# Attention phase: the low-part subtractions of the split q and k moved from the vector engine to GpSimd, with the related waits re-cut

A Trainium2 kernel in raw Bass, reviewed for correctness before it was run.

## The reference

~~~python
import numpy as np
import jax
import jax.numpy as jnp
def _softmax(x, axis=-1):
    return jax.nn.softmax(x, axis=axis)
def _gelu(x):
    return jax.nn.gelu(x, approximate=True)
def _silu(x):
    return jax.nn.silu(x)
def _sigmoid(x):
    return jax.nn.sigmoid(x)
def _layernorm(x, axis=-1, eps=1e-05):
    m = jnp.mean(x, axis=axis, keepdims=True)
    v = jnp.var(x, axis=axis, keepdims=True)
    return (x - m) / jnp.sqrt(v + eps)
def _scatter_add(tgt, idx, src, axis=0):
    return tgt.at[idx].add(src)
def _segment_sum(src, seg, n):
    return jax.ops.segment_sum(src, seg, n)
kernel_name = 'mk_seq_preln_d1_jaxref_r8_865fb7'
def setup_inputs(seed: int=0):
    np.random.seed(seed)
    _w = jnp.asarray
    def _L0_attn_setup():
        import jax, jax.numpy as jnp
        import numpy as np
        from jax import lax
        B, S, H = (2, 256, 256)
        NH, NKV, HD = (32, 8, 64)
        NG = NH // NKV
        THETA = 500000.0
        GATE_NORM = 16.0
        def _rope_cos_sin(seq_len, dtype):
            inv_freq = 1.0 / THETA ** (jnp.arange(0, HD, 2, dtype=jnp.float32) / HD)
            freqs = jnp.arange(seq_len, dtype=jnp.float32)[:, None] * inv_freq[None, :]
            emb = jnp.concatenate([freqs, freqs], axis=-1)
            return (jnp.cos(emb).astype(dtype), jnp.sin(emb).astype(dtype))
        def _rotate_half(x):
            x1, x2 = jnp.split(x, 2, axis=-1)
            return jnp.concatenate([-x2, x1], axis=-1)
        def _apply_rope(x, cos, sin):
            return x * cos[None, None] + _rotate_half(x) * sin[None, None]
        def _teacher(hs, wq, wk, wv, wo):
            b, s, _ = hs.shape
            q = (hs @ wq.T).reshape(b, s, NH, HD).transpose(0, 2, 1, 3)
            k = (hs @ wk.T).reshape(b, s, NKV, HD).transpose(0, 2, 1, 3)
            v = (hs @ wv.T).reshape(b, s, NKV, HD).transpose(0, 2, 1, 3)
            k = jnp.repeat(k, NG, axis=1)
            v = jnp.repeat(v, NG, axis=1)
            cos, sin = _rope_cos_sin(s, hs.dtype)
            q = _apply_rope(q, cos, sin)
            k = _apply_rope(k, cos, sin)
            scores = jnp.einsum('bhqd,bhkd->bhqk', q, k) / jnp.sqrt(jnp.float32(HD)).astype(hs.dtype)
            causal = jnp.tril(jnp.ones((s, s), dtype=bool))
            scores = jnp.where(causal[None, None], scores, jnp.finfo(scores.dtype).min)
            probs = jax.nn.softmax(scores, axis=-1)
            o = jnp.einsum('bhqk,bhkd->bhqd', probs, v)
            o = o.transpose(0, 2, 1, 3).reshape(b, s, NH * HD)
            return o @ wo.T
        def _gla_scan(q, k, v, g):
            b = q.shape[0]
            to_scan = lambda x: x.transpose(1, 0, 2, 3)
            S0 = jnp.zeros((b, NH, HD, HD), q.dtype)
            def step(Sstate, x):
                qt, kt, vt, gt = x
                Sstate = Sstate * jnp.exp(gt)[..., None] + kt[..., :, None] * vt[..., None, :]
                ot = jnp.einsum('bhk,bhkv->bhv', qt, Sstate)
                return (Sstate, ot)
            _, o = lax.scan(step, S0, (to_scan(q), to_scan(k), to_scan(v), to_scan(g)))
            return o.transpose(1, 0, 2, 3)
        def _student(hs, wq_s, wk_s, wv_s, wo_s):
            b, s, _ = hs.shape
            q = (hs @ wq_s.T).reshape(b, s, NH, HD)
            k = (hs @ wk_s.T).reshape(b, s, NKV, HD)
            v = (hs @ wv_s.T).reshape(b, s, NKV, HD)
            g = k
            k = jnp.repeat(k, NG, axis=2)
            v = jnp.repeat(v, NG, axis=2)
            g = jnp.repeat(g, NG, axis=2)
            q = jax.nn.softmax(q.astype(jnp.float32), axis=-1).astype(v.dtype)
            k = jax.nn.softmax(k.astype(jnp.float32), axis=-1).astype(v.dtype)
            g = (jax.nn.log_sigmoid(g.astype(jnp.float32)) / GATE_NORM).astype(v.dtype)
            o = _gla_scan(q, k, v, g)
            o = o.reshape(b, s, NH * HD)
            return o @ wo_s.T
        def _reference_tuple_inner(hidden_states, wq, wk, wv, wo, wq_s, wk_s, wv_s, wo_s):
            o_teacher = lax.stop_gradient(_teacher(hidden_states, wq, wk, wv, wo))
            o_student = _student(hidden_states, wq_s, wk_s, wv_s, wo_s)
            return (o_teacher, o_student)
        key = jax.random.key(seed)
        ks = jax.random.split(key, 9)
        s = 0.02
        return {'hidden_states': jax.random.normal(ks[0], (B, S, H), jnp.float32), 'wq': jax.random.normal(ks[1], (NH * HD, H), jnp.float32) * s, 'wk': jax.random.normal(ks[2], (NKV * HD, H), jnp.float32) * s, 'wv': jax.random.normal(ks[3], (NKV * HD, H), jnp.float32) * s, 'wo': jax.random.normal(ks[4], (H, NH * HD), jnp.float32) * s, 'wq_s': jax.random.normal(ks[5], (NH * HD, H), jnp.float32) * s, 'wk_s': jax.random.normal(ks[6], (NKV * HD, H), jnp.float32) * s, 'wv_s': jax.random.normal(ks[7], (NKV * HD, H), jnp.float32) * s, 'wo_s': jax.random.normal(ks[8], (H, NH * HD), jnp.float32) * s}
    _L0_attn_in = _L0_attn_setup()
    def _L0_ffn_setup():
        import jax, jax.numpy as jnp
        import numpy as np
        NUM_EXPERTS = 8
        TOP_K = 2
        EMB = 256
        MLP = 512
        B, S = (4, 128)
        key = jax.random.key(seed)
        ks = jax.random.split(key, 5)
        scale_x = 1.0
        return {'x': jax.random.normal(ks[0], (B, S, EMB), dtype=jnp.float32), 'gate_kernel': jax.random.normal(ks[1], (EMB, NUM_EXPERTS), dtype=jnp.float32) / np.sqrt(EMB), 'w0_kernel': jax.random.normal(ks[2], (NUM_EXPERTS, EMB, MLP), dtype=jnp.float32) / np.sqrt(EMB), 'w1_kernel': jax.random.normal(ks[3], (NUM_EXPERTS, EMB, MLP), dtype=jnp.float32) / np.sqrt(EMB), 'wo_kernel': jax.random.normal(ks[4], (NUM_EXPERTS, MLP, EMB), dtype=jnp.float32) / np.sqrt(MLP)}
    _L0_ffn_in = _L0_ffn_setup()
    _d = {'L0_attn_hidden_states': _L0_attn_in['hidden_states'], 'L0_attn_wq': _L0_attn_in['wq'], 'L0_attn_wk': _L0_attn_in['wk'], 'L0_attn_wv': _L0_attn_in['wv'], 'L0_attn_wo': _L0_attn_in['wo'], 'L0_attn_wq_s': _L0_attn_in['wq_s'], 'L0_attn_wk_s': _L0_attn_in['wk_s'], 'L0_attn_wv_s': _L0_attn_in['wv_s'], 'L0_attn_wo_s': _L0_attn_in['wo_s'], 'L0_ffn_gate_kernel': _L0_ffn_in['gate_kernel'], 'L0_ffn_w0_kernel': _L0_ffn_in['w0_kernel'], 'L0_ffn_w1_kernel': _L0_ffn_in['w1_kernel'], 'L0_ffn_wo_kernel': _L0_ffn_in['wo_kernel']}
    _x0 = _d['L0_attn_hidden_states']
    _d['L0_attn_hidden_states'] = jax.random.normal(jax.random.fold_in(jax.random.key(seed), 1), (8, 256, 256), dtype=_x0.dtype)
    del _x0
    return _d
def reference(L0_attn_hidden_states, L0_attn_wq, L0_attn_wk, L0_attn_wv, L0_attn_wo, L0_attn_wq_s, L0_attn_wk_s, L0_attn_wv_s, L0_attn_wo_s, L0_ffn_gate_kernel, L0_ffn_w0_kernel, L0_ffn_w1_kernel, L0_ffn_wo_kernel):
    def _L0_attn_ref(hidden_states, wq, wk, wv, wo, wq_s, wk_s, wv_s, wo_s):
        import jax, jax.numpy as jnp
        import numpy as np
        from jax import lax
        B, S, H = (2, 256, 256)
        NH, NKV, HD = (32, 8, 64)
        NG = NH // NKV
        THETA = 500000.0
        GATE_NORM = 16.0
        def _rope_cos_sin(seq_len, dtype):
            inv_freq = 1.0 / THETA ** (jnp.arange(0, HD, 2, dtype=jnp.float32) / HD)
            freqs = jnp.arange(seq_len, dtype=jnp.float32)[:, None] * inv_freq[None, :]
            emb = jnp.concatenate([freqs, freqs], axis=-1)
            return (jnp.cos(emb).astype(dtype), jnp.sin(emb).astype(dtype))
        def _rotate_half(x):
            x1, x2 = jnp.split(x, 2, axis=-1)
            return jnp.concatenate([-x2, x1], axis=-1)
        def _apply_rope(x, cos, sin):
            return x * cos[None, None] + _rotate_half(x) * sin[None, None]
        def _teacher(hs, wq, wk, wv, wo):
            b, s, _ = hs.shape
            q = (hs @ wq.T).reshape(b, s, NH, HD).transpose(0, 2, 1, 3)
            k = (hs @ wk.T).reshape(b, s, NKV, HD).transpose(0, 2, 1, 3)
            v = (hs @ wv.T).reshape(b, s, NKV, HD).transpose(0, 2, 1, 3)
            k = jnp.repeat(k, NG, axis=1)
            v = jnp.repeat(v, NG, axis=1)
            cos, sin = _rope_cos_sin(s, hs.dtype)
            q = _apply_rope(q, cos, sin)
            k = _apply_rope(k, cos, sin)
            scores = jnp.einsum('bhqd,bhkd->bhqk', q, k) / jnp.sqrt(jnp.float32(HD)).astype(hs.dtype)
            causal = jnp.tril(jnp.ones((s, s), dtype=bool))
            scores = jnp.where(causal[None, None], scores, jnp.finfo(scores.dtype).min)
            probs = jax.nn.softmax(scores, axis=-1)
            o = jnp.einsum('bhqk,bhkd->bhqd', probs, v)
            o = o.transpose(0, 2, 1, 3).reshape(b, s, NH * HD)
            return o @ wo.T
        def _gla_scan(q, k, v, g):
            b = q.shape[0]
            to_scan = lambda x: x.transpose(1, 0, 2, 3)
            S0 = jnp.zeros((b, NH, HD, HD), q.dtype)
            def step(Sstate, x):
                qt, kt, vt, gt = x
                Sstate = Sstate * jnp.exp(gt)[..., None] + kt[..., :, None] * vt[..., None, :]
                ot = jnp.einsum('bhk,bhkv->bhv', qt, Sstate)
                return (Sstate, ot)
            _, o = lax.scan(step, S0, (to_scan(q), to_scan(k), to_scan(v), to_scan(g)))
            return o.transpose(1, 0, 2, 3)
        def _student(hs, wq_s, wk_s, wv_s, wo_s):
            b, s, _ = hs.shape
            q = (hs @ wq_s.T).reshape(b, s, NH, HD)
            k = (hs @ wk_s.T).reshape(b, s, NKV, HD)
            v = (hs @ wv_s.T).reshape(b, s, NKV, HD)
            g = k
            k = jnp.repeat(k, NG, axis=2)
            v = jnp.repeat(v, NG, axis=2)
            g = jnp.repeat(g, NG, axis=2)
            q = jax.nn.softmax(q.astype(jnp.float32), axis=-1).astype(v.dtype)
            k = jax.nn.softmax(k.astype(jnp.float32), axis=-1).astype(v.dtype)
            g = (jax.nn.log_sigmoid(g.astype(jnp.float32)) / GATE_NORM).astype(v.dtype)
            o = _gla_scan(q, k, v, g)
            o = o.reshape(b, s, NH * HD)
            return o @ wo_s.T
        def _reference_tuple_inner(hidden_states, wq, wk, wv, wo, wq_s, wk_s, wv_s, wo_s):
            o_teacher = lax.stop_gradient(_teacher(hidden_states, wq, wk, wv, wo))
            o_student = _student(hidden_states, wq_s, wk_s, wv_s, wo_s)
            return (o_teacher, o_student)
        return _reference_tuple_inner(hidden_states, wq, wk, wv, wo, wq_s, wk_s, wv_s, wo_s)[0]
    def _L0_ffn_ref(x, gate_kernel, w0_kernel, w1_kernel, wo_kernel):
        import jax, jax.numpy as jnp
        import numpy as np
        NUM_EXPERTS = 8
        TOP_K = 2
        EMB = 256
        MLP = 512
        B, S = (4, 128)
        gate_logits = jnp.einsum('bsd,de->bse', x, gate_kernel)
        top_k_weights, top_k_indices = jax.lax.top_k(gate_logits, TOP_K)
        top_k_weights = jax.nn.softmax(top_k_weights.astype(jnp.float32), axis=-1).astype(x.dtype)
        one_hot = jax.nn.one_hot(top_k_indices, NUM_EXPERTS, dtype=x.dtype)
        combine = jnp.einsum('bsk,bske->bse', top_k_weights, one_hot)
        h0 = jnp.einsum('bsd,edm->bsem', x, w0_kernel)
        h1 = jnp.einsum('bsd,edm->bsem', x, w1_kernel)
        inter = jax.nn.silu(h0) * h1
        out = jnp.einsum('bse,bsem,emd->bsd', combine, inter, wo_kernel)
        return out
    x = L0_attn_hidden_states
    x = x + _L0_attn_ref(_layernorm(x, axis=-1), L0_attn_wq, L0_attn_wk, L0_attn_wv, L0_attn_wo, L0_attn_wq_s, L0_attn_wk_s, L0_attn_wv_s, L0_attn_wo_s)
    x = x + _L0_ffn_ref(_layernorm(x, axis=-1), L0_ffn_gate_kernel, L0_ffn_w0_kernel, L0_ffn_w1_kernel, L0_ffn_wo_kernel)
    return x
_drawn_inputs = setup_inputs
def setup_inputs(seed=0):
    import zlib
    import numpy as np
    out = dict(_drawn_inputs(seed))
    spreads = {}
    factors = {'L0_attn_wq': 3.864, 'L0_attn_wk': 3.175}
    for name, (base, spread) in spreads.items():
        noise = np.random.default_rng([zlib.crc32(name.encode()), seed]).standard_normal(out[name].shape)
        drawn = base * np.exp(spread * noise) if base else spread * noise
        out[name] = jnp.asarray(drawn.astype(out[name].dtype))
    for name, factor in factors.items():
        out[name] = (out[name] * factor).astype(out[name].dtype)
    return out
~~~

## The kernel before

This version passed the check below.

Parts that the change does not touch are left out, as marked.

~~~python
from contextlib import ExitStack
import numpy as np
import concourse.bass as bass
import concourse.mybir as mybir
F32 = mybir.dt.float32
F32R = mybir.dt.float32r
BF16 = mybir.dt.bfloat16
I32 = mybir.dt.int32
U32 = mybir.dt.uint32
ALU = mybir.AluOpType
ACT = mybir.ActivationFunctionType
AX = mybir.AxisListType
P = 128
BATCH, SEQ, EMB = 8, 256, 256
HEADS, KV_HEADS, HD = 32, 8, 64
GROUP = HEADS // KV_HEADS
KT = EMB // P
TT = SEQ // P
TILES = BATCH * TT
TOKENS = BATCH * SEQ
QK = (GROUP + 1) * HD
GW = QK + HD
PAIRS = GROUP // 2
THETA = 500000.0
EPS = 1e-5
MASKED = -1e30
STACK = GROUP * P + 3 * HD
EXPERTS, MLP = 8, 512
MT = MLP // P
BLOCKS = TOKENS * 2 // P + EXPERTS - 1
PAIRS_ALL = 2 * TOKENS
RSQRT_MAGIC = 1597463007.0
SILU = ACT.Silu
RING = 3
WI, WO = 2 * KT * MLP, MT * EMB
PIECES = 2 * EXPERTS
PIECE = EXPERTS * WI // PIECES
RAW = 3
HALF = KV_HEADS // 2
ATTN_TABLE = 3 * SEQ + 3 * P
PIECES_ATTN = [("k", 0), ("q", 0), ("q", 1), ("v", 0), ("q", 2), ("k", 1), ("q", 3), ("v", 1), ("q", 4), ("o", 0),
               ("q", 5), ("o", 1), ("q", 6), ("o", 2), ("q", 7), ("o", 3), ("o", 4), ("o", 5), ("o", 6), ("o", 7)]
SPLITS = [(5, 6), (7, 8, 9), (10, 11), (12, 13), (14, 15), (16,), (17,), (18, 19)]
EARLY = 5
SLOTS = 4
PIECE_COLS = 512
def shape_constants():
# ... lines 48 to 58 left out
    rev = np.tile(EXPERTS - np.arange(EXPERTS, dtype=np.float32), TILES)
    steps = np.tile(P * np.arange(TILES, dtype=np.float32), EXPERTS)
# ... lines 61 to 64 left out
    route = np.concatenate([before, ones, np.tile(np.concatenate([rev, steps, starts]), (P, 1)),
                            np.tile(np.concatenate([lanes, groups, earlier]), (P, 1)), lanes[:, None]], 1)
    return np.ascontiguousarray(attn, np.float32), np.ascontiguousarray(route, np.float32)
def attention(nc, ctx, t, x_all, r=None):
    def sb(name, shape, dt=F32):
        return ctx.enter_context(nc.sbuf_tensor(name, shape, dt))
    def sem(name):
        return ctx.enter_context(nc.semaphore(name))
# ... lines 73 to 111 left out
    def bank(name):
        return ctx.enter_context(nc.psum_tensor(name, [P, 512], F32))
# ... lines 114 to 153 left out
    TURNS = BATCH * KV_HEADS
    LAST = BATCH - 1
    def known(b, at):
        return isinstance(b, int) and b == at
    def turn_of(b, g):
        return b * KV_HEADS + g
    def back(b, g, k):
        return (b, g - k) if g >= k else (b - 1, g - k + KV_HEADS)
    def past(b, g, k):
        return not isinstance(b, int) or turn_of(b, g) >= k
    def prepares(b, g):
        return not (known(b, LAST) and g >= KV_HEADS - 2)
    def batches(eng, turn):
# ... lines 167 to 175 left out
    def _(sp):
        def load_piece(i):
            if i >= SLOTS:
                sp.wait_ge(w_split, i - SLOTS + 1)
            sp.dma_start(raw[:, i % SLOTS, :], t["w_attn"][:, i, :]).then_inc(raw_in[i % SLOTS], 16)
        def move_q(m, s, first=False):
            sp.wait_ge(q_hi, m + 1)
            if not first:
                sp.wait_ge(s_ps, (m - 1) * GROUP)
            for a in range(2):
                sp.dma_start(qT[HD + a * 32:HD + a * 32 + 32, s, :, :].bitcast(F32),
                             q_split[:, 1, a, :].bitcast(F32)).then_inc(q_in[s], 16)
            sp.wait_ge(q_lo, m + 1)
            for a in range(2):
                sp.dma_start(qT[a * 32:a * 32 + 32, s, :, :].bitcast(F32),
                             q_split[:, 0, a, :].bitcast(F32)).then_inc(q_in[s], 16)
        def move_k(b, half):
            sp.wait_ge(k_hi, 2 * b + half + 1)
            if b > 0:
                sp.wait_ge(s_ps, (b * KV_HEADS + half * HALF + HALF - KV_HEADS) * GROUP)
            for a in range(2):
                for form, at in ((0, HD), (1, 0)):
                    sp.dma_start(kT[at + a * 32:at + a * 32 + 32, half, form, :, :].bitcast(F32),
                                 k_split[:, 1, a, :].bitcast(F32)).then_inc(k_in[half], 16)
            sp.wait_ge(k_lo, 2 * b + half + 1)
            for a in range(2):
                for form, at in ((0, 0), (1, HD)):
                    sp.dma_start(kT[at + a * 32:at + a * 32 + 32, half, form, :, :].bitcast(F32),
                                 k_split[:, 0, a, :].bitcast(F32)).then_inc(k_in[half], 16)
        def turn(b, g):
            if prepares(b, g):
# ... lines 207 to 231 left out
        for s in range(2):
            sp.wait_ge(q_in[s], 64 * (TURNS // 2))
            sp.wait_ge(k_in[s], 128 * BATCH)
    @block.tensor
    def _(pe):
# ... lines 237 to 257 left out
        def project_q(b, g, a):
            piece = PIECES_ATTN.index(("q", g))
            if a == 0:
# ... lines 261 to 263 left out
                if past(b, g, 1):
                    pe.wait_ge(q_parts, turn_of(b, g))
            mm = columns(q_bank, piece, a)
            if a == 1:
# ... lines 268 to 290 left out
        def scores(b, g, h):
            ps = s_bank[h % 2]
            pe.wait_ge(s_read, turn_of(b, g) * GROUP + h + 1)
            for tt in range(TT):
                for form in range(2):
# ... lines 296 to 298 left out
        def prob_transposes(b, g, h):
            ps = p_bank[h % 2]
            pe.wait_ge(probs_done, turn_of(b, g) * GROUP + h + 3)
            pe.wait_ge(pT_lo_done, turn_of(b, g) * GROUP + h + 3)
            for at in range(0, 3 * P, P):
                mm = nc.tensor.transpose(ps[:, at:at + P], probs[:, h, at:at + P], ident)
            mm.then_inc(pT_ps, 1)
        def values(b, g, odd):
# ... lines 307 to 316 left out
            for kt in range(TT):
                for v, pT in ((v_hi, pT_hi), (v_lo, pT_hi), (v_hi, pT_lo)):
# ... lines 319 to 322 left out
                    else:
                        mm = nc.tensor.matmul(out[:, :, P:2 * P], v[:, kt, form], heads[:, :, 2 * P:3 * P],
                                              start=False, stop=True, skip_group_check=True)
                    first = False
            if odd:
                mm.then_inc(o_ps, 1)
        def output(b, g, tt):
            piece = PIECES_ATTN.index(("o", g))
            if tt == 0:
                weights_split(b, piece)
                pe.wait_ge(o_lo_done, turn_of(b, g) + 1)
                if g == 0 and not known(b, 0):
                    pe.wait_ge(y_added, b)
            for pair in range(PAIRS):
                for i, (o, w) in enumerate(((oT_hi, wo_hi), (oT_lo, wo_hi), (oT_hi, wo_lo))):
                    first, last = pair == 0 and i == 0, pair == PAIRS - 1 and i == 2
                    mm = nc.tensor.matmul(y_bank[:, tt * EMB:(tt + 1) * EMB], o[:, pair, tt * P:(tt + 1) * P],
                                          w[:, piece, pair * EMB:(pair + 1) * EMB],
                                          start=(g == 0 and tt == 0 and first), stop=(g == KV_HEADS - 1 and last),
                                          skip_group_check=True)
            if g == KV_HEADS - 1 and tt == TT - 1:
                mm.then_inc(y_ps, 1)
        def turn(b, g):
            pe.wait_ge(q_in[g % 2], (b * (KV_HEADS // 2) + g // 2 + 1) * 64)
            if g % HALF == 0:
                pe.wait_ge(k_in[g // HALF], b * 128 + 128)
            scores(b, g, 0)
            ahead = (b, g + 2) if g < KV_HEADS - 2 else (b + 1, g + 2 - KV_HEADS)
            if prepares(b, g):
                project_q(*ahead, 0)
            if past(b, g, 1):
                prob_transposes(*back(b, g, 1), 2)
            scores(b, g, 1)
            if past(b, g, 1):
                prob_transposes(*back(b, g, 1), 3)
            if prepares(b, g):
                project_q(*ahead, 1)
            if g == 5 and not known(b, LAST):
                x_transposes(b + 1)
            if past(b, g, 2):
                output(*back(b, g, 2), 0)
            scores(b, g, 2)
            scores(b, g, 3)
            if past(b, g, 1):
                if known(b, 0) and g == 1:
                    pe.wait_ge(zeroed, 1)
                values(*back(b, g, 1), 0)
            if known(b, 0) and g == 0:
                project_v(0, 0)
            if g == 1:
                project_k(b, 1)
            if g == 2:
                project_v(b, 1)
            if not known(b, LAST):
                if g == 5:
                    project_k(b + 1, 0)
                if g == 6:
                    project_v(b + 1, 0)
            if past(b, g, 2):
                output(*back(b, g, 2), 1)
            prob_transposes(b, g, 0)
            if past(b, g, 1):
                values(*back(b, g, 1), 1)
            prob_transposes(b, g, 1)
        pe.wait_ge(consts_in, 16)
# ... lines 388 to 392 left out
        batches(pe, turn)
        prob_transposes(LAST, KV_HEADS - 1, 2)
        prob_transposes(LAST, KV_HEADS - 1, 3)
        output(LAST, KV_HEADS - 2, 0)
        output(LAST, KV_HEADS - 2, 1)
        values(LAST, KV_HEADS - 1, 0)
        values(LAST, KV_HEADS - 1, 1)
        output(LAST, KV_HEADS - 1, 0)
        output(LAST, KV_HEADS - 1, 1)
    @block.scalar
    def _(act):
        def x_hi(b):
            act.wait_ge(xT_ps, b + 1)
            nc.scalar.copy(xT_hi[:, :, :], kv_bank[:, :].rearrange("p (k q) -> p k q", k=KT)).then_inc(xT_hi_done, 1)
        def high_q(b, g, first=False):
            m = turn_of(b, g)
            act.wait_ge(q_rotated, m + 1)
            if not first:
                before = back(b, g, 1)
                act.wait_ge(q_in[before[1] % 2], (before[0] * (KV_HEADS // 2) + before[1] // 2 + 1) * 64)
            nc.scalar.copy(q_split[:, 1, :, :], rotated[:, :, :]).then_inc(q_hi, 1)
        def high_k(b, half):
            act.wait_ge(k_rotated, 2 * b + half + 1)
            if half == 1:
                act.wait_ge(k_in[0], b * 128 + 128)
            elif not known(b, 0):
                act.wait_ge(k_in[1], b * 128)
            nc.scalar.copy(k_split[:, 1, :, :], k_cos[:, :, :]).then_inc(k_hi, 1)
        def high_v(b, half):
            act.wait_ge(v_ps, 2 * b + half + 1)
            if known(b, 0):
                if half == 0:
                    act.wait_ge(zeroed, 1)
            else:
                act.wait_ge(o_ps, (b - 1) * KV_HEADS + (half + 1) * HALF)
            at = slice(2 * half * HALF + 1, 2 * half * HALF + 2 * HALF + 1, 2)
            nc.scalar.copy(v_blocks(v_hi)[:, :, at, :],
                           kv_bank[:, :].rearrange("p (t g d) -> p t g d", t=TT, d=HD)).then_inc(v_hi_done, 1)
        def exponentials(b, g, h):
            s, i = h % 2, turn_of(b, g) * GROUP + h
            act.wait_ge(s_read, i + 3)
            act.wait_ge(probs_done, i + 1)
# ... lines 435 to 438 left out
        def probs_hi(b, g, h):
            act.wait_ge(pT_ps, turn_of(b, g) * GROUP + h + 5)
            nc.scalar.copy(pT_hi[:, h, :], p_bank[h % 2][:, 0:3 * P]).then_inc(pT_hi_done, 1)
        def out_hi(b, g):
            act.wait_ge(o_ps, turn_of(b, g) + 1)
            nc.scalar.copy(oT_hi[:, :, :], o_bank[:, :].rearrange("p (pair q) -> p pair q", pair=PAIRS)).then_inc(o_hi_done, 1)
        def split_w(i):
            act.wait_ge(raw_in[i % SLOTS], 16 * (i // SLOTS + 1))
            nc.scalar.copy(w_hi[:, i, :], raw[:, i % SLOTS, :]).then_inc(w_hi_done, 1)
        def turn(b, g):
            ahead = (b, g + 2) if g < KV_HEADS - 2 else (b + 1, g + 2 - KV_HEADS)
            if past(b, g, 1):
                probs_hi(*back(b, g, 1), 2)
            exponentials(b, g, 0)
            exponentials(b, g, 1)
            if past(b, g, 1):
                probs_hi(*back(b, g, 1), 3)
            if g == 2:
                high_k(b, 1)
            if g == 3:
                high_v(b, 1)
            if not known(b, LAST):
                if g == 5:
                    x_hi(b + 1)
# ... lines 463 to 466 left out
            exponentials(b, g, 2)
            if prepares(b, g):
                high_q(*ahead)
            exponentials(b, g, 3)
            probs_hi(b, g, 0)
            if known(b, 0):
                for i in SPLITS[g]:
                    split_w(i)
            if known(b, 0) and g == 0:
                high_v(0, 0)
            if past(b, g, 1):
                out_hi(*back(b, g, 1))
            probs_hi(b, g, 1)
        act.sem_inc(exp_done, 2)
# ... lines 481 to 483 left out
        high_k(0, 0)
        high_q(0, 0, True)
        split_w(3)
        high_q(0, 1)
        split_w(4)
        batches(act, turn)
        probs_hi(LAST, KV_HEADS - 1, 2)
        probs_hi(LAST, KV_HEADS - 1, 3)
        out_hi(LAST, KV_HEADS - 1)
    @block.vector
    def _(dve):
        chain = [0]
        def wait_own(ins):
            chain[0] += 1
            ins.then_inc(step, 1)
            dve.wait_ge(step, chain[0])
        def normalise(b, first=False):
            if not first:
                dve.wait_ge(xT_ps, b)
            for tt in range(TT):
                at = bass.ds(b * TT + tt, 1)
                ins = nc.vector.tensor_scalar(xn[:, tt, :], x_all[:, at, :].rearrange("p o e -> p (o e)"),
                                              moments[:, at, 0:1].rearrange("p o e -> p (o e)"), rstd[:, at],
                                              ALU.subtract, ALU.mult)
            ins.then_inc(xn_done, 1)
        def x_lo(b):
            dve.wait_ge(xT_hi_done, b + 1)
            nc.vector.tensor_tensor(xT_lo[:, :, :], kv_bank[:, :].rearrange("p (k q) -> p k q", k=KT),
                                    xT_hi[:, :, :].bitcast(F32), ALU.subtract).then_inc(xT_lo_done, 1)
        def rope_q(m, first=False):
            dve.wait_ge(q_ps, m + 1)
            if not first:
                dve.wait_ge(q_rotated, m)
            halves = q_bank[:, :].rearrange("p (a t) -> p a t", a=2)
            nc.vector.tensor_tensor(by_cos[:, :, :], halves, cos, ALU.mult)
            nc.vector.tensor_tensor(by_sin[:, :, :], halves[:, ::-1, :], sin, ALU.mult).then_inc(q_parts, 1)
        def rope_k(b, half):
            dve.wait_ge(k_ps, 2 * b + half + 1)
            if half == 1 or not known(b, 0):
                dve.wait_ge(k_hi, 2 * b + half)
            halves = kv_bank[:, :].rearrange("p (a t) -> p a t", a=2)
            nc.vector.tensor_tensor(k_cos[:, :, :], halves, cos, ALU.mult)
            nc.vector.tensor_tensor(k_sin[:, :, :], halves[:, ::-1, :], sin, ALU.mult).then_inc(k_parts, 1)
        def low_q(b, g, first=False):
            dve.wait_ge(q_hi, turn_of(b, g) + 1)
            if not first:
                before = back(b, g, 1)
                dve.wait_ge(q_in[before[1] % 2], (before[0] * (KV_HEADS // 2) + before[1] // 2 + 1) * 64)
            nc.vector.tensor_tensor(q_split[:, 0, :, :], rotated[:, :, :], q_split[:, 1, :, :].bitcast(F32),
                                    ALU.subtract).then_inc(q_lo, 1)
        def low_k(b, half):
            dve.wait_ge(k_hi, 2 * b + half + 1)
            if half == 1:
                dve.wait_ge(k_in[0], b * 128 + 128)
            elif not known(b, 0):
                dve.wait_ge(k_in[1], b * 128)
            nc.vector.tensor_tensor(k_split[:, 0, :, :], k_cos[:, :, :], k_split[:, 1, :, :].bitcast(F32),
                                    ALU.subtract).then_inc(k_lo, 1)
        def low_v(b, half):
            dve.wait_ge(v_hi_done, 2 * b + half + 1)
            at = slice(2 * half * HALF + 1, 2 * half * HALF + 2 * HALF + 1, 2)
            nc.vector.tensor_tensor(v_blocks(v_lo)[:, :, at, :], kv_bank[:, :].rearrange("p (t g d) -> p t g d", t=TT, d=HD),
                                    v_blocks(v_hi)[:, :, at, :].bitcast(F32), ALU.subtract).then_inc(v_lo_done, 1)
        def maxima(b, g, h):
            s, i = h % 2, turn_of(b, g) * GROUP + h
            dve.wait_ge(s_ps, i + 1)
            dve.wait_ge(exp_done, i + 1)
            dve.sem_inc(dve_passed, 1)
            nc.vector.tensor_tensor_reduce(masked[:, s, 0:P], s_bank[s][:, 0:P], mask[:, P:2 * P], -(HD ** -0.5), 3e38,
                                           ALU.add, ALU.min, neg_max[:, s, 0:1])
            nc.vector.tensor_tensor_reduce(masked[:, s, P:3 * P], s_bank[s][:, SEQ:2 * SEQ], mask[:, 0:2 * P],
                                           -(HD ** -0.5), 3e38, ALU.add, ALU.min, neg_max[:, s, 1:2]).then_inc(s_read, 1)
        def inverses(b, g, h):
            s = h % 2
            dve.wait_ge(exp_done, turn_of(b, g) * GROUP + h + 3)
            nc.vector.reciprocal(inv_sums[:, s, :], sums[:, s, :]).then_inc(inv_done, 1)
        def probs_lo(b, g, h):
            dve.wait_ge(pT_hi_done, turn_of(b, g) * GROUP + h + 1)
            nc.vector.tensor_tensor(pT_lo[:, h, :], p_bank[h % 2][:, 0:3 * P], pT_hi[:, h, :].bitcast(F32),
                                    ALU.subtract).then_inc(pT_lo_done, 1)
        def out_lo(b, g):
            dve.wait_ge(o_hi_done, turn_of(b, g) + 1)
            nc.vector.tensor_tensor(oT_lo[:, :, :], o_bank[:, :].rearrange("p (pair q) -> p pair q", pair=PAIRS),
                                    oT_hi[:, :, :].bitcast(F32), ALU.subtract).then_inc(o_lo_done, 1)
        def add_out(b):
            dve.wait_ge(y_ps, b + 1)
            xs = x_all[:, bass.ds(b * TT, TT), :]
            nc.vector.tensor_tensor(xs, xs, y_bank[:, :].rearrange("p (t e) -> p t e", t=TT), ALU.add).then_inc(y_added, 1)
        def row_stats(b):
            dve.wait_ge(y_added, b + 1)
            for tile in range(TT):
                at = b * TT + tile
                nc.vector.bn_stats(r["stats"][:, bass.ds(at, 1), :].rearrange("p o s -> p (o s)"),
                                   x_all[:, bass.ds(at, 1), :].rearrange("p o e -> p (o e)"))
        def split_w(i):
            dve.wait_ge(w_hi_done, i + 1)
            nc.vector.tensor_tensor(w_lo[:, i, :], raw[:, i % SLOTS, :], w_hi[:, i, :].bitcast(F32),
                                    ALU.subtract).then_inc(w_split, 1)
        def turn(b, g):
            ahead = (b, g + 2) if g < KV_HEADS - 2 else (b + 1, g + 2 - KV_HEADS)
            maxima(b, g, 0)
            maxima(b, g, 1)
            if past(b, g, 1):
                probs_lo(*back(b, g, 1), 2)
            inverses(b, g, 0)
            if prepares(b, g):
                rope_q(turn_of(b, g) + 2)
            inverses(b, g, 1)
            if past(b, g, 1):
                probs_lo(*back(b, g, 1), 3)
            if g == 5 and not known(b, LAST):
                x_lo(b + 1)
            maxima(b, g, 2)
            maxima(b, g, 3)
            if g == 2:
                low_k(b, 1)
            if g == 3:
                low_v(b, 1)
                if not known(b, 0):
                    row_stats(b - 1)
            if not known(b, LAST):
                if g == 6:
                    low_k(b + 1, 0)
                if g == 7:
                    low_v(b + 1, 0)
            inverses(b, g, 2)
            if prepares(b, g):
                low_q(*ahead)
            if g == 4 and not known(b, LAST):
                normalise(b + 1)
            probs_lo(b, g, 0)
            inverses(b, g, 3)
            if known(b, 0):
                for i in SPLITS[g]:
                    split_w(i)
            if g == 1 and not known(b, 0):
                add_out(b - 1)
            if known(b, 0) and g == 0:
                low_v(0, 0)
            if past(b, g, 1):
                out_lo(*back(b, g, 1))
            probs_lo(b, g, 1)
            if g == 1:
                rope_k(b, 1)
            if g == 5 and not known(b, LAST):
                rope_k(b + 1, 0)
        dve.sem_inc(s_read, 2)
        dve.sem_inc(pT_lo_done, 4)
        def layernorm_moments(a, b):
            for i in range(a, b):
                ins = nc.vector.bn_aggr(moments[:, i, :], stats[:, i, :])
            wait_own(ins)
            v, y, w = newton[:, 0, a:b], newton[:, 1, a:b], newton[:, 2, a:b]
            wait_own(nc.vector.tensor_scalar(v, moments[:, a:b, 1], EPS, None, ALU.add))
            wait_own(nc.vector.tensor_scalar(w.bitcast(I32), v.bitcast(I32), 1, None, ALU.logical_shift_right))
            wait_own(nc.vector.tensor_scalar(y.bitcast(I32), w.bitcast(I32), -1.0, RSQRT_MAGIC, ALU.mult, ALU.add))
            for i in range(4):
                wait_own(nc.vector.tensor_tensor(w, y, y, ALU.mult))
                wait_own(nc.vector.tensor_tensor(w, w, v, ALU.mult))
                wait_own(nc.vector.tensor_scalar(w, w, -0.5, 1.5, ALU.mult, ALU.add))
                wait_own(nc.vector.tensor_tensor(rstd[:, a:b] if i == 3 else y, y, w, ALU.mult))
        dve.wait_ge(x_first_in, 16)
        for i in range(TT):
            ins = nc.vector.bn_stats(stats[:, i, :], x_all[:, i, :])
        wait_own(ins)
        layernorm_moments(0, TT)
        normalise(0, True)
        split_w(0)
        x_lo(0)
        split_w(1)
        dve.wait_ge(consts_in, 16)
        rope_k(0, 0)
        split_w(2)
        dve.wait_ge(x_rest_in, 16)
        for i in range(TT, TT + 4):
            nc.vector.bn_stats(stats[:, i, :], x_all[:, i, :])
        low_k(0, 0)
        rope_q(0, True)
        for i in range(TT + 4, TT + 7):
            nc.vector.bn_stats(stats[:, i, :], x_all[:, i, :])
        low_q(0, 0, True)
        rope_q(1)
        split_w(3)
        for i in range(TT + 7, TILES):
            ins = nc.vector.bn_stats(stats[:, i, :], x_all[:, i, :])
        wait_own(ins)
        low_q(0, 1)
        split_w(4)
        layernorm_moments(TT, TILES)
        batches(dve, turn)
        probs_lo(LAST, KV_HEADS - 1, 2)
        probs_lo(LAST, KV_HEADS - 1, 3)
        out_lo(LAST, KV_HEADS - 1)
        add_out(LAST)
    @block.gpsimd
    def _(pool):
        def rotate_q(m, first=False):
            pool.wait_ge(q_parts, m + 1)
            if not first:
                pool.wait_ge(q_lo, m)
            nc.gpsimd.tensor_tensor(rotated[:, :, :], by_cos[:, :, :], by_sin[:, :, :], ALU.add).then_inc(q_rotated, 1)
        def rotate_k(b, half):
            pool.wait_ge(k_parts, 2 * b + half + 1)
            nc.gpsimd.tensor_tensor(k_cos[:, :, :], k_cos[:, :, :], k_sin[:, :, :], ALU.add).then_inc(k_rotated, 1)
        def divide(b, g, h):
            s, i = h % 2, turn_of(b, g) * GROUP + h
            pool.wait_ge(inv_done, i + 1)
            pool.wait_ge(pT_ps, i + 1)
            pool.sem_inc(pool_passed, 1)
            nc.gpsimd.tensor_scalar(probs[:, h, 0:P], exps[:, s, 0:P], inv_sums[:, s, 0:1], 1.0, ALU.mult, ALU.mult)
            nc.gpsimd.tensor_scalar(probs[:, h, P:3 * P], exps[:, s, P:3 * P], inv_sums[:, s, 1:2], 1.0,
                                    ALU.mult, ALU.mult).then_inc(probs_done, 1)
        def turn(b, g):
            divide(b, g, 0)
            divide(b, g, 1)
            if prepares(b, g):
                rotate_q(turn_of(b, g) + 2)
            divide(b, g, 2)
            divide(b, g, 3)
            if g == 1:
                rotate_k(b, 1)
            if g == 5 and not known(b, LAST):
                rotate_k(b + 1, 0)
        pool.sem_inc(probs_done, 2)
        pool.sem_inc(pT_ps, GROUP)
        for z in (v_hi[:, :, :], v_lo[:, :, :]):
            ins = nc.gpsimd.memset(z.bitcast(F32), 0.0)
        ins.then_inc(zeroed, 1)
        rotate_k(0, 0)
        rotate_q(0, True)
        rotate_q(1)
        batches(pool, turn)
def route(nc, ctx, t, x_all, r):
    def sb(name, shape, dt=F32):
        return ctx.enter_context(nc.sbuf_tensor(name, shape, dt))
    def sem(name):
        return ctx.enter_context(nc.semaphore(name))
    TE = TILES * EXPERTS
    SPAN = 4
    SPANS = TILES // SPAN
    at = 2 * P + 2 * TE + (BLOCKS + 1) * EXPERTS
    EE = EXPERTS * EXPERTS
    consts = sb("route_tables", [P, at + P + 2 * TILES + EE + 1])
    before, ones = consts[:, 0:P], consts[:, P:2 * P]
    rev = consts[:, 2 * P:2 * P + TE].rearrange("p (t e) -> p t e", e=EXPERTS)
    steps = consts[:, 2 * P + TE:2 * P + 2 * TE].rearrange("p (e t) -> p e t", e=EXPERTS)
    starts = consts[:, 2 * P + 2 * TE:at].rearrange("p (b e) -> p b e", e=EXPERTS)
    lanes, groups, lane = consts[:, at:at + P], consts[:, at + P:at + P + 2 * TILES], consts[:, at + P + 2 * TILES + EE:]
    experts_before = consts[:, at + P + 2 * TILES:at + P + 2 * TILES + EE].rearrange("p (e f) -> p e f", f=EXPERTS)
    before_16 = sb("before_16", [P, P], BF16)
    ones_16 = sb("ones_16", [P, P], BF16)
    ident = sb("route_ident", [P, P])
    gate = sb("gate_in", [P, KT, EXPERTS])
    stats = r["stats"]
    moments = sb("moments2", [P, TILES, 2])
    rstd = sb("rstd2", [P, TILES])
    newton = sb("newton2", [P, 2, TILES])
    half = TILES * EMB
    xn = r["w_out"][:, 0:half].rearrange("p (t e) -> p t e", e=EMB)
# ... lines 743 to 770 left out
    tr_bank = [[ctx.enter_context(nc.psum_tensor(f"tr{i}_{k}", [P, SPAN * P], F32)) for k in range(KT)] for i in range(2)]
    lT_bank = ctx.enter_context(nc.psum_tensor("lT_bank", [P, SPAN * P], F32))
    logit_bank = ctx.enter_context(nc.psum_tensor("logit_bank", [P, 512], F32))
    rank_bank = ctx.enter_context(nc.psum_tensor("rank_bank", [P, 512], F32))
    pair_bank = ctx.enter_context(nc.psum_tensor("pair_bank", [P, 512], F32))
# ... lines 776 to 811 left out
    def _(pe):
# ... lines 813 to 821 left out
        def gate_logits(i):
            if i >= 1:
                pe.wait_ge(lT_done, i)
            for k in range(KT):
                pe.wait_ge(xT_done, i * KT + k + 1)
                nc.tensor.matmul(lT_bank[0:EXPERTS, :], gate[:, k, :], xT[:, k, :],
                                 start=(k == 0), stop=(k == KT - 1)).then_inc(lT_ps, 1)
        def back(i):
            pe.wait_ge(lT_done, i + 1)
            for tile in range(SPAN):
# ... lines 832 to 837 left out
        for i in range(SPANS):
# ... lines 839 to 841 left out
            if i >= 1:
                back(i - 1)
        back(SPANS - 1)
        pe.wait_ge(both_done, 1)
        nc.tensor.matmul(rank_bank[:, 0:TE], before_16[:, :], both[:, :, :].rearrange("p t e -> p (t e)"), start=True,
                         stop=False, skip_group_check=True)
        for tile in range(TILES):
            after = TILES - tile
            m = both[:, tile, :].rearrange("p (o e) -> p o e", o=1).to_broadcast([P, after, EXPERTS])
            mm = nc.tensor.matmul(rank_bank[:, (tile + 1) * EXPERTS:TE + EXPERTS].rearrange("p (t e) -> p t e", e=EXPERTS),
                                  ones_16[:, :], m, start=False, stop=(tile == TILES - 1), skip_group_check=True)
        mm.then_inc(ranks_ps, 1)
        pe.wait_ge(block_lane_done, 1)
# ... lines 855 to 861 left out
    def _(act):
# ... lines 863 to 894 left out
        act.wait_ge(xn_out, 16 * SPANS)
    @block.gpsimd
    def _(pool):
        for i in range(PIECES):
            pool.wait_ge(piece_hi_done, i + 1)
            cols = slice(i * PIECE, (i + 1) * PIECE)
            nc.gpsimd.tensor_tensor(r["w_lo"][:, cols], w_raw[:, i % RAW, :], r["w_hi"][:, cols].bitcast(F32),
                                    ALU.subtract).then_inc(piece_split, 1)
    @block.vector
    def _(dve):
# ... lines 905 to 924 left out
        for i in range(TILES):
            nc.vector.tensor_scalar(xn[:, i, :], x_all[:, i, :], moments[:, i, 0:1], rstd[:, i:i + 1],
                                    ALU.subtract, ALU.mult).then_inc(xn_done, 1)
        def over_experts(a):
            return a.rearrange("p (t o) -> p t o", o=1).to_broadcast([P, TILES, EXPERTS])
# ... lines 930 to 945 left out
        nc.vector.tensor_tensor(both[:, :, :], hot[0][:, :, :], hot[1][:, :, :], ALU.add).then_inc(both_done, 1)
        nc.vector.tensor_tensor(gap[:, :], best[:, 1, :], best[:, 0, :], ALU.subtract).then_inc(gap_done, 1)
        dve.wait_ge(exp_done, 1)
        wait_own(nc.vector.tensor_scalar(code[:, :], gap[:, :], 1.0, None, ALU.add))
# ... lines 950 to 994 left out
def experts(nc, ctx, t, x_all, r):
    def sb(name, shape, dt=F32):
        return ctx.enter_context(nc.sbuf_tensor(name, shape, dt))
    def sem(name):
        return ctx.enter_context(nc.semaphore(name))
# ... lines 1000 to 1010 left out
    def bank(name):
        return ctx.enter_context(nc.psum_tensor(name, [P, 512], F32))
# ... lines 1013 to 1049 left out
    def _(pe):
        def x_transposes(q, p, first=False):
            j = q * RING + p
            pe.wait_ge(xs_in[p], q * 16 + 16)
# ... lines 1054 to 1068 left out
        def g_transposes(j):
# ... lines 1070 to 1072 left out
            mm.then_inc(gT_ps, 1)
        def output(j, expert, first=False):
            pe.wait_ge(gT_done, j + 1)
            if not first:
# ... lines 1077 to 1130 left out
    def _(dve):
        def gate_rows(j, first=False):
            dve.wait_ge(silu_done, j + 1)
            dve.wait_ge(h1_ps, j + 1)
# ... lines 1135 to 1137 left out
        def x_lo(j, p):
            dve.wait_ge(xT_hi_done, j + 1)
            nc.vector.tensor_tensor(xT_lo[:, p, :], tx[:, 0:KT * P], xT_hi[:, p, :].bitcast(F32),
                                    ALU.subtract).then_inc(xT_lo_done, 1)
        def y_copy(q, p):
            dve.wait_ge(yb_ps, q * RING + p + 1)
# ... lines 1144 to 1156 left out
    @block.gpsimd
    def _(pool):
        def gather(q, p):
            j = q * RING + p
            if not isinstance(q, int) or q > 0:
                pool.wait_ge(xT_ps, j - RING + 1)
                pool.sem_inc(pool_passed, 1)
            nc.gpsimd.tensor_copy(from_now[:, p:p + 1], r["from_token"][:, bass.ds(j, 1)]).then_inc(from_ready, 1)
            pool.wait_ge(from_ready, j + 1)
            pool.sem_inc(pool_passed, 1)
            pool.indirect_dma_start(
                out=xs[:, p, :], out_offset=None, in_=t["xn"],
                in_offset=bass.IndirectOffsetOnAxis(ap=from_now[:, p:p + 1], axis=0)).then_inc(xs_in[p], 16)
        def scatter(q, p):
            j = q * RING + p
            pool.wait_ge(y_done, j + 1)
            if not is_block(q, p, 0):
                pool.wait_ge(y_out[(p - 1) % RING], (q + 1 if p else q) * 16)
            pool.sem_inc(pool_passed, 1)
            nc.gpsimd.tensor_copy(to_now[:, p:p + 1], r["to_pair"][:, bass.ds(j, 1)]).then_inc(to_ready, 1)
            pool.wait_ge(to_ready, j + 1)
            pool.sem_inc(pool_passed, 1)
            pool.indirect_dma_start(
# ... lines 1180 to 1188 left out
def combine(nc, ctx, t, x_all, r):
    LOADS = 8
    SPAN = TILES // LOADS
    ya = ctx.enter_context(nc.sbuf_tensor("ya", [P, 2, TILES, EMB], F32))
    pairs_in = [ctx.enter_context(nc.semaphore(f"pairs_in{i}")) for i in range(LOADS)]
    weighed = ctx.enter_context(nc.semaphore("weighed"))
    summed = ctx.enter_context(nc.semaphore("summed"))
    stored = ctx.enter_context(nc.semaphore("stored"))
# ... lines 1197 to 1226 left out
def program(nc, t):
    t = dict(t)
    t["xn"] = nc.dram_tensor("xn_rows", [TOKENS, EMB], F32).ap()
    t["y_pairs"] = nc.dram_tensor("y_pairs", [P + PAIRS_ALL, EMB], F32).ap()
    with ExitStack() as outer:
        x_all = outer.enter_context(nc.sbuf_tensor("x_all", [P, TILES, EMB], F32))
        r = {
            "stats": outer.enter_context(nc.sbuf_tensor("stats2", [P, TILES, 6], F32)),
            "to_pair": outer.enter_context(nc.sbuf_tensor("to_pair", [P, BLOCKS], U32)),
            "from_token": outer.enter_context(nc.sbuf_tensor("from_token", [P, BLOCKS], U32)),
            "weights": outer.enter_context(nc.sbuf_tensor("weights", [P, 2, TILES], F32)),
            "owners": outer.enter_context(nc.sbuf_tensor("owners", [P, BLOCKS + 1], I32)),
# ... lines 1239 to 1241 left out
        with ExitStack() as ctx:
            r["w_out"] = ctx.enter_context(nc.sbuf_tensor("experts_w_out", [P, EXPERTS * WO], F32))
            r["w_out_in"] = ctx.enter_context(nc.semaphore("w_out_in"))
            r["w_raw"] = r["w_out"][:, TILES * EMB:TILES * EMB + RAW * PIECE].rearrange("p (i c) -> p i c", c=PIECE)
            r["piece_in"] = [ctx.enter_context(nc.semaphore(f"piece_in{i}")) for i in range(RAW)]
            r["w_hi"] = ctx.enter_context(nc.sbuf_tensor("experts_w_hi", [P, EXPERTS * WI], F32R))
            r["w_lo"] = ctx.enter_context(nc.sbuf_tensor("experts_w_lo", [P, EXPERTS * WI], F32R))
# ... lines 1249 to 1269 left out
def kernel(L0_attn_hidden_states, L0_attn_wq, L0_attn_wk, L0_attn_wv, L0_attn_wo, L0_attn_wq_s, L0_attn_wk_s,
# ... lines 1271 to 1277 left out
    t = {name: nc.dram_tensor(name, a.shape, mybir.dt.from_np(a.dtype), kind="ExternalInput").ap()
         for name, a in arrays.items()}
    t["out"] = nc.dram_tensor("out", (BATCH, SEQ, EMB), F32, kind="ExternalOutput").ap()
# ... lines 1281 to 1283 left out
~~~

## The change

The vector engine carries the most work per turn in the attention phase, so the two subtractions that form the low halves of the split q and k (`low_q`, `low_k`) move to GpSimd, which already does the rope additions. Each is placed at the end of a GpSimd turn, after the four `divide` calls, where its inputs are already available. `rope_k` now waits for `k_lo`, because the last reader of `k_cos` sits on another engine. `rotate_q` drops its `q_lo` wait, because the earlier reader of `rotated` now precedes it on its own queue.

~~~diff
--- before.py
+++ after.py
@@ -519,27 +519,12 @@
             nc.vector.tensor_tensor(by_sin[:, :, :], halves[:, ::-1, :], sin, ALU.mult).then_inc(q_parts, 1)
         def rope_k(b, half):
             dve.wait_ge(k_ps, 2 * b + half + 1)
             if half == 1 or not known(b, 0):
-                dve.wait_ge(k_hi, 2 * b + half)
+                dve.wait_ge(k_lo, 2 * b + half)
             halves = kv_bank[:, :].rearrange("p (a t) -> p a t", a=2)
             nc.vector.tensor_tensor(k_cos[:, :, :], halves, cos, ALU.mult)
             nc.vector.tensor_tensor(k_sin[:, :, :], halves[:, ::-1, :], sin, ALU.mult).then_inc(k_parts, 1)
-        def low_q(b, g, first=False):
-            dve.wait_ge(q_hi, turn_of(b, g) + 1)
-            if not first:
-                before = back(b, g, 1)
-                dve.wait_ge(q_in[before[1] % 2], (before[0] * (KV_HEADS // 2) + before[1] // 2 + 1) * 64)
-            nc.vector.tensor_tensor(q_split[:, 0, :, :], rotated[:, :, :], q_split[:, 1, :, :].bitcast(F32),
-                                    ALU.subtract).then_inc(q_lo, 1)
-        def low_k(b, half):
-            dve.wait_ge(k_hi, 2 * b + half + 1)
-            if half == 1:
-                dve.wait_ge(k_in[0], b * 128 + 128)
-            elif not known(b, 0):
-                dve.wait_ge(k_in[1], b * 128)
-            nc.vector.tensor_tensor(k_split[:, 0, :, :], k_cos[:, :, :], k_split[:, 1, :, :].bitcast(F32),
-                                    ALU.subtract).then_inc(k_lo, 1)
         def low_v(b, half):
             dve.wait_ge(v_hi_done, 2 * b + half + 1)
             at = slice(2 * half * HALF + 1, 2 * half * HALF + 2 * HALF + 1, 2)
             nc.vector.tensor_tensor(v_blocks(v_lo)[:, :, at, :], kv_bank[:, :].rearrange("p (t g d) -> p t g d", t=TT, d=HD),
@@ -594,22 +579,16 @@
             if g == 5 and not known(b, LAST):
                 x_lo(b + 1)
             maxima(b, g, 2)
             maxima(b, g, 3)
-            if g == 2:
-                low_k(b, 1)
             if g == 3:
                 low_v(b, 1)
                 if not known(b, 0):
                     row_stats(b - 1)
             if not known(b, LAST):
-                if g == 6:
-                    low_k(b + 1, 0)
                 if g == 7:
                     low_v(b + 1, 0)
             inverses(b, g, 2)
-            if prepares(b, g):
-                low_q(*ahead)
             if g == 4 and not known(b, LAST):
                 normalise(b + 1)
             probs_lo(b, g, 0)
             inverses(b, g, 3)
@@ -656,19 +635,16 @@
         split_w(2)
         dve.wait_ge(x_rest_in, 16)
         for i in range(TT, TT + 4):
             nc.vector.bn_stats(stats[:, i, :], x_all[:, i, :])
-        low_k(0, 0)
         rope_q(0, True)
         for i in range(TT + 4, TT + 7):
             nc.vector.bn_stats(stats[:, i, :], x_all[:, i, :])
-        low_q(0, 0, True)
         rope_q(1)
         split_w(3)
         for i in range(TT + 7, TILES):
             ins = nc.vector.bn_stats(stats[:, i, :], x_all[:, i, :])
         wait_own(ins)
-        low_q(0, 1)
         split_w(4)
         layernorm_moments(TT, TILES)
         batches(dve, turn)
         probs_lo(LAST, KV_HEADS - 1, 2)
@@ -678,14 +654,27 @@
     @block.gpsimd
     def _(pool):
         def rotate_q(m, first=False):
             pool.wait_ge(q_parts, m + 1)
-            if not first:
-                pool.wait_ge(q_lo, m)
             nc.gpsimd.tensor_tensor(rotated[:, :, :], by_cos[:, :, :], by_sin[:, :, :], ALU.add).then_inc(q_rotated, 1)
         def rotate_k(b, half):
             pool.wait_ge(k_parts, 2 * b + half + 1)
             nc.gpsimd.tensor_tensor(k_cos[:, :, :], k_cos[:, :, :], k_sin[:, :, :], ALU.add).then_inc(k_rotated, 1)
+        def low_q(b, g, first=False):
+            pool.wait_ge(q_hi, turn_of(b, g) + 1)
+            if not first:
+                before = back(b, g, 1)
+                pool.wait_ge(q_in[before[1] % 2], (before[0] * (KV_HEADS // 2) + before[1] // 2 + 1) * 64)
+            nc.gpsimd.tensor_tensor(q_split[:, 0, :, :], rotated[:, :, :], q_split[:, 1, :, :].bitcast(F32),
+                                    ALU.subtract).then_inc(q_lo, 1)
+        def low_k(b, half):
+            pool.wait_ge(k_hi, 2 * b + half + 1)
+            if half == 1:
+                pool.wait_ge(k_in[0], b * 128 + 128)
+            elif not known(b, 0):
+                pool.wait_ge(k_in[1], b * 128)
+            nc.gpsimd.tensor_tensor(k_split[:, 0, :, :], k_cos[:, :, :], k_split[:, 1, :, :].bitcast(F32),
+                                    ALU.subtract).then_inc(k_lo, 1)
         def divide(b, g, h):
             s, i = h % 2, turn_of(b, g) * GROUP + h
             pool.wait_ge(inv_done, i + 1)
             pool.wait_ge(pT_ps, i + 1)
@@ -699,8 +688,14 @@
             if prepares(b, g):
                 rotate_q(turn_of(b, g) + 2)
             divide(b, g, 2)
             divide(b, g, 3)
+            if prepares(b, g):
+                low_q(*(b, g + 2) if g < KV_HEADS - 2 else (b + 1, g + 2 - KV_HEADS))
+            if g == 2:
+                low_k(b, 1)
+            if g == 6 and not known(b, LAST):
+                low_k(b + 1, 0)
             if g == 1:
                 rotate_k(b, 1)
             if g == 5 and not known(b, LAST):
                 rotate_k(b + 1, 0)
@@ -709,10 +704,13 @@
         for z in (v_hi[:, :, :], v_lo[:, :, :]):
             ins = nc.gpsimd.memset(z.bitcast(F32), 0.0)
         ins.then_inc(zeroed, 1)
         rotate_k(0, 0)
+        low_k(0, 0)
         rotate_q(0, True)
+        low_q(0, 0, True)
         rotate_q(1)
+        low_q(0, 1)
         batches(pool, turn)
 def route(nc, ctx, t, x_all, r):
     def sb(name, shape, dt=F32):
         return ctx.enter_context(nc.sbuf_tensor(name, shape, dt))
~~~

## The check

The check is the build for the chip, then a run in the instruction-level simulator with its race detector on. The run must end, and the outputs must be finite and agree with the reference within bounds. The ways it can end:

A. it passes
B. a data race: two accesses to the same memory (SBUF, PSUM or DRAM) that nothing orders, a PSUM bank conflict among them
C. a semaphore race: a wait that different increments can meet, or an increment or clear that is not ordered with a wait and can change what the wait sees
D. deadlock or hang: instructions wait on each other for ever, whether the build finds the cycle, the simulator stops, or the run times out
E. NaN or inf turns up in an output or on the way
F. wrong values: finite, but they differ from the reference by more than the check allows
G. a read of memory that was never written or still holds another tile's data, or an access out of bounds
H. the build refuses the kernel: no space, an operand or instruction that the hardware rules do not allow, or a check of the builder such as low-precision accumulation
I. the chip stops the program with an error

## The review, before the run

**`rotated` (least trusted).** GpSimd writes it in `rotate_q`. ACT reads it in `high_q`, and GpSimd now reads it in `low_q`.
- Read after write: `rotate_q` → `q_rotated` → `high_q` → `q_hi` → `low_q`. A semaphore chain covers it, although both ends are on GpSimd.
- Rewrite against ACT: `low_q(m-1)` waits `q_hi >= m` on the GpSimd queue before `rotate_q(m)`, so `high_q(m-1)` has finished.
- Rewrite against `low_q(m-1)`: only GpSimd program order remains. The order is `rotate_q(0)`, `low_q(0,0)`, `rotate_q(1)`, `low_q(0,1)`. After that, turn t does `rotate_q(t+2)` after `divide 1` and `low_q(t+2)` after `divide 3`.
- No semaphore path leads from `low_q(m-1)` back to `rotate_q(m)`. `q_parts` comes from `rope_q(m)`, which waits only `q_ps` and `q_rotated`.
- This is a same-engine write after read. The Trainium skill's GPSIMD Engine Reference says each core serves its own 16 partitions and starts the next instruction after finishing its share. Both instructions are elementwise on the same partitions, so the read precedes the write. The remaining risk is a detector that demands a semaphore even for this.

**`k_cos`, `k_sin`.** `rope_k` now has `dve.wait_ge(k_lo, 2 * b + half)`, which counts exactly the earlier `low_k` calls. `low_k` follows `k_hi`, which follows `k_rotated`, so ACT's read and `rotate_k`'s reads are covered too.

**`q_split`, `k_split`.**
- The low half is rewritten only after `q_in` shows the previous turn's four DMAs (4 × 16 = 64), or `k_in` the previous half's eight (128).
- The high half is rewritten by ACT after the same counts. These include the low DMAs, hence `low_q` or `low_k`.

**Counts.** `q_lo` rises once per q: two at startup and one per `prepares` turn, 64 in all. `k_lo` rises at startup, at g == 2, and at g == 6 except in the last batch, 16 in all. SP's waits on both are unchanged. Each semaphore has one incrementing engine.

**Deadlock, steady state.**
- `low_q(t+2)` sits after `divide(t,3)`, which needs `exponentials(t,3)`. ACT runs that after `high_q(t+2)`.
- `high_q` has itself waited for the same `q_in` value, so `low_q` finds both waits already met.
- `low_k(b,1)` at g == 2 is similar: `high_k(b,1)` precedes `exponentials 2`, with the same `k_in` wait.
- PE needs `q_in` for t+2 only at turn t+2. The chain to `divide(t,3)` uses PE only through `prob_transposes(t,0)`.
- ACT's `high_q(t+3)` in turn t+1 needs `low_q(t+2)` from GpSimd turn t, which is earlier.
- SP may now sit in `move_q` until the end of GpSimd turn t. The pieces in `SPLITS[t]` serve PE turn t+1 or later, while `inverses(t,3)` precedes the DVE `split_w` calls of that turn. No cycle appears, though part of SP's order is not shown.

**Deadlock, startup.** `low_k(0,0)` waits for `k_hi` 1 and `low_q(0,0)` for `q_hi` 1. `low_q(0,1)` waits for `q_hi` 2 and `q_in[0] >= 64`. DVE carried the same constraints before `batches`, so SP could not have depended on the turns there. `split_w(4)` is only freer now.

**Order lost on DVE.** `rope_q` guards `by_cos` with `q_rotated`. `low_v`, `x_lo`, `out_lo` and `probs_lo` each wait on their own ACT semaphore. `normalise` waits `xT_ps`. None leaned on the removed waits. PSUM accesses keep their guards.

**Build.** All new GpSimd operands are in SBUF; the skill's PSUM page bars GpSimd from PSUM. A GpSimd float32 subtraction into the F32R `w_lo` already exists in `route`. `rotate_q` previously carried two waits on a GpSimd `tensor_tensor`, the same form as `low_q`. In `low_q(*(b, g + 2) if ... else (...))` the star applies to the whole conditional, so it parses as intended.

**Numerics and reads.** The operation and operands are unchanged, and every input is written first.

Chances: A 0.69, B 0.20, C 0.02, D 0.04, E 0.005, F 0.015, G 0.01, H 0.015, I 0.005.
Forecast: A

## The result

The version failed with a data race.

~~~text
RaceCondition: Single-core race (core 0)
WRITE(rotated) without proper synchronization with prior op READ(rotated) which is Pool instruction #11, but this WRITE is only synchronized with Pool instructions through #10.
Prior Instruction I-5584 :  PL TensorTensor wait:S[q_hi]>=1 out=[dt.float32r@q_split_set:[[1024, 128], [1, 512]]] in=[dt.float32@rotated_set:[[512, 128], [1, 512]], dt.float32@q_split_set+512:[[1024, 128], [1, 512]]] op=AluOpType.subtract  update:S[q_lo]++1
Current Instruction I-5586 :  PL TensorTensor wait:S[q_parts]>=2 out=[dt.float32@rotated_set:[[512, 128], [1, 512]]] in=[dt.float32@by_cos_set:[[512, 128], [1, 512]], dt.float32@by_sin_set:[[512, 128], [1, 512]]] op=AluOpType.add  update:S[q_rotated]++1
~~~

## The repair

A later version passed the same check. Against the failing version:

~~~diff
--- before.py
+++ after.py
@@ -649,18 +649,20 @@
         batches(dve, turn)
         probs_lo(LAST, KV_HEADS - 1, 2)
         probs_lo(LAST, KV_HEADS - 1, 3)
         out_lo(LAST, KV_HEADS - 1)
         add_out(LAST)
     @block.gpsimd
     def _(pool):
         def rotate_q(m, first=False):
             pool.wait_ge(q_parts, m + 1)
+            if not first:
+                pool.wait_ge(q_lo, m)
             nc.gpsimd.tensor_tensor(rotated[:, :, :], by_cos[:, :, :], by_sin[:, :, :], ALU.add).then_inc(q_rotated, 1)
         def rotate_k(b, half):
             pool.wait_ge(k_parts, 2 * b + half + 1)
             nc.gpsimd.tensor_tensor(k_cos[:, :, :], k_cos[:, :, :], k_sin[:, :, :], ALU.add).then_inc(k_rotated, 1)
         def low_q(b, g, first=False):
             pool.wait_ge(q_hi, turn_of(b, g) + 1)
             if not first:
                 before = back(b, g, 1)
                 pool.wait_ge(q_in[before[1] % 2], (before[0] * (KV_HEADS // 2) + before[1] // 2 + 1) * 64)
~~~

## Why

**The fault.** The change moved `low_q` from DVE to GpSimd and removed two lines from `rotate_q`: `if not first:` and `pool.wait_ge(q_lo, m)`. `low_q` reads `rotated`, and the next `rotate_q` overwrites it. After the change, only their order in the GpSimd queue holds the two apart.

**The pair in the message.** The waits identify both instructions.
- The prior one waits `S[q_hi]>=1`, subtracts and raises `q_lo`. That is `low_q(0, 0, True)`, since `turn_of(0, 0) + 1` is 1.
- The current one waits `S[q_parts]>=2`, adds and raises `q_rotated`. That is `rotate_q(1)`, since `m + 1` is 2.

They are neighbours in the startup code: `low_q(0, 0, True)`, then `rotate_q(1)`.

**Why nothing orders them.**
1. `rotate_q(1)` waits only for `q_parts` at 2.
2. The second increment of `q_parts` comes from `rope_q(1)` on DVE.
3. `rope_q(1)` waits `q_ps` at 2 and `q_rotated` at 1. The latter shows that `rotate_q(0, True)` has completed.
4. Nothing in that printed chain waits for `q_lo`, the only semaphore that `low_q` raises.

This matches the tool's wording. The READ is Pool instruction #11, and the WRITE "is only synchronized with Pool instructions through #10". It is consistent with #10 being `rotate_q(0, True)`, the last GpSimd compute instruction before that `low_q`, though the message does not name #10. The wording also shows that the detector did not count program order on the Pool queue as synchronisation for this pair.

**The contrast on the k side.** `k_cos` has the same shape: `low_k` reads it on GpSimd and `rotate_k` writes it on GpSimd. There the change kept a semaphore path. `rope_k` now has `dve.wait_ge(k_lo, 2 * b + half)`, and `rotate_k` waits for `k_parts`, which `rope_k` raises. So `rotate_k` is ordered after the earlier `low_k` by way of DVE.

**The repair.** It restores `if not first:` and `pool.wait_ge(q_lo, m)` in `rotate_q`, and nothing else. `low_q` for index m-1 raises `q_lo` to m, so every overwrite after the first waits until the previous read has completed.

GpSimd waits here on its own earlier work, so the order must allow it. `rotate_q(1)` needs 1, and `low_q(0, 0, True)` stands before it. `rotate_q(2)`, in the first turn, needs 2, and `low_q(0, 1)` stands before `batches`. In turn t, `rotate_q(t+2)` needs t+2, which `low_q(t+1)` supplies at the end of turn t-1. The later version passed, so the moved work and the re-cut `rope_k` wait are sound under this check.

The added wait is a real completion order between the two accesses, not an exemption from the check.

**What is not settled.** The tool stopped at the first pair. The printed lines suggest that later trips had the same gap, because `q_parts` in turn t depends on `q_in` for turn t and not on `low_q(t+1)`. Some lines are left out, and no run shows a report for those trips. No run shows that the data would have been wrong.

## On a chip

Probably only the checker objects. The Trainium skill's GPSIMD Engine Reference says each core serves its own 16 partitions and starts the next instruction after finishing its share, and both instructions touch the same elements of `rotated` on the same partitions. The page's warning concerns stale reads of partitions another core wrote, it does not treat this overwrite after a read by name, and no chip run is shown.

## The review in hindsight

The review found the exact pair and put it first as least trusted. It wrote "Rewrite against `low_q(m-1)`: only GpSimd program order remains" and "No semaphore path leads from `low_q(m-1)` back to `rotate_q(m)`". It named the cause, gave B 0.20 and chose A.

The step that went wrong was to rest the forecast on "Both instructions are elementwise on the same partitions, so the read precedes the write." That may well hold on the cores, but it argues from how they run, whereas the check is a race detector. The assumption was that the detector grants same-queue order. The review voiced the doubt, "a detector that demands a semaphore even for this", but weighed it against no line of code.

The printed code gave some ground for the doubt. On DVE, `wait_own` puts a semaphore between dependent instructions of one engine in `layernorm_moments`, though there the later instruction reads what the earlier one wrote. On the k side, the change itself carried `k_lo` through `rope_k`, so `k_cos` had a path that `rotated` lacked. In `rotate_q` the argument `first` was left with no use, marking where an ordering had gone.

The rest held up: the repaired version kept the moved work, the counts and the `rope_k` wait, and it passed.

## What to carry to other kernels

When work moves onto the engine that rewrites its input buffer, do not drop the semaphore wait on the ground that both now share a queue. In the run above the race detector did not count GpSimd program order, even for an overwrite after a read of the same partitions. For each buffer, trace a chain of waits from the last reader's increment to the next writer. If the chain reaches only the previous writer, keep a wait on the reader's own semaphore and check that its increment stands earlier in the queue.
